# A change to a kernel

A Trainium2 kernel in raw Bass. Each change is traced through the code before it is run; then its result is given, and at the end why.

## The inputs

The reference program's inputs, by name, type and shape:

~~~text
x: float32 [12500, 64]
src: int32 [212500]
dst: int32 [212500]
edge_attr_64: float32 [212500, 64]
L0_gnn_W: float32 [64]
L1_gnn_W1_l: float32 [128, 64]
L1_gnn_b1: float32 [128]
L1_gnn_W1_r: float32 [128, 64]
L1_gnn_W2_l: float32 [64, 128]
L1_gnn_b2: float32 [64]
L1_gnn_W2_r: float32 [64, 128]
L2_gnn_W_fc: float32 [64, 64]
L2_gnn_W_fcr: float32 [64, 64]
L2_gnn_loop_W: float32 [64, 64]
L3_gnn_W: float32 [64, 64]
L3_gnn_b: float32 [64]
~~~

## The kernel

This version passes the check below. Parts that the changes do not touch are left out, as marked.

~~~python
import numpy as np
import concourse.bass as bass
from concourse import mybir
from contextlib import ExitStack
P = 128
N, F, E, HID = 12500, 64, 212500, 128
T = -(-N // P)
CH = 8
GE = CH * P
G = -(-E // GE)
SLOTS = 4
SG = 8
G2 = G // 2
B7 = 7
UT = 2 * B7
TURNS = T // UT
NBAT = T // B7
BL = 12
SB = BL * P
AT = (0, 1, 2, 4, 5)
NS = len(AT)
STEPS = NS * NBAT
HL = STEPS * SB
LEAD = HL - G2 * GE
F1, F3 = F + 1, 3 * F
D3 = 3 * F1
TW = D3 + 1
XR = 4
OHB = 4
BIG = 3.0e38
KC = 2048
LK = 11
NK = 18
KL = KC // P
FIRST = 128
PAD = 16383
BURST = 11
SEG = 4
GPK = KC // GE
GP = G // GPK
FLAT = 16512
RING, OHOT, BIGB = SLOTS * CH * TW * 2, OHB * GE * 2, 17408 * 4
WLAST = (P - 1) * 2
assert G % (2 * SG) == 0 and T % UT == 0 and 0 < LEAD and NS * SB * NBAT >= G2 * GE
assert E <= KC * P and G * GE <= KC * P and N < PAD and KC == 1 << LK and KC * P == 1 << NK
def gnn_kernel(nc, x, first_dst, dst_blk, dst_cols, src_cols, src_keys, dst_keys, ea2, w0, w1, b1, w2, b2, wfcr, wfc,
# ... lines 47 to 49 left out
    ALU = mybir.AluOpType
    ACT = mybir.ActivationFunctionType
    AX = mybir.AxisListType
    ds = bass.ds
    ctx = ExitStack()
    with ctx:
        def sb(name, shape, dt=fp32):
            return ctx.enter_context(nc.sbuf_tensor(name, shape, dt))
        def sem(name):
            return ctx.enter_context(nc.semaphore(name))
        def dram(name, shape, dt=fp32):
            return nc.dram_tensor(name, shape, dt, kind="Internal").ap()
# ... lines 62 to 73 left out
        ohf = ohs[:, 0:CH * P * 4].bitcast(fp32).rearrange("p (k e) -> p k e", k=CH)
        def part(at, n):
            return flat[:, RING + OHOT + at * 4:RING + OHOT + (at + n) * 4].bitcast(fp32)
        xs = sb("xs", [P, T, F])
        hk = sb("hk", [P, T, F])
        dcol = sb("dcol", [P, G * CH])
        idx = sb("idx", [P, G * CH], i32)
        dinv = sb("dinv", [P, T])
        has = sb("has", [P, T])
        nhas = sb("nhas", [P, T])
# ... lines 84 to 109 left out
        agg, cen, sq, hrow, lin = [batch[:, a * B7 * F:b * B7 * F].rearrange("p (t c) -> p t c", t=B7)
                                   for a, b in ((0, 3), (3, 4), (4, 5), (5, 6), (6, 8))]
# ... lines 112 to 126 left out
        scol = part(4 * KC, G * CH)
# ... lines 128 to 138 left out
        pair = ctx.enter_context(nc.psum_tensor("pair", [P, 2 * 512], fp32))
        bank = [pair[:, 0:512], pair[:, 512:1024]]
        fixed = ctx.enter_context(nc.psum_tensor("fixed", [P, 512], fp32))
        wide = ctx.enter_context(nc.psum_tensor("wide", [P, 3 * 512], fp32))
        flip = [ctx.enter_context(nc.psum_tensor(f"flip{i}", [P, 512], fp32))[:, :] for i in range(2)]
# ... lines 144 to 152 left out
        def sems(p, names):
            return {n: sem(f"{n}_{p}") for n in names.split()}
# ... lines 155 to 169 left out
        NIN = 15
        NCONST = 12 + NK - LK
        NB = BL // 2
        ND = 6
        U1 = NS * NB + ND
        U2, U4 = 4, 3
        N0, N1, N2, N3, N4 = 11, 7, 10, 15, 4
        def settle(eng):
            eng.sem_inc(s_settled, 1)
        def load_last(eng, table, t):
            return eng.value_load(lasts[table][0:1, ds(t, 1)], min_val=0, max_val=G - 1)
        def visits(eng, t, a, b, visit):
            visit(a, a + t, True)
            with eng.If(a < b):
                with eng.Fori(a, b) as g:
                    visit(g + 1, g + t + 1, False)
        def seven(tile, m, a=0, b=F):
            return tile[:, ds(m * B7, B7), a:b]
        def each(col, n=F):
            return col.unsqueeze(2).to_broadcast([P, B7, n])
        marks = {}
# ... lines 191 to 200 left out
        def _(pool):
# ... lines 202 to 221 left out
            for p in range(5):
                s = q[p]
                rows_at = landed[p // 3]
                pool.wait_ge(s_tab[p], 16 if p == 0 else 16 * NBAT)
                for g in range(G):
                    slot, st = g % SLOTS, g // SG % 2
# ... lines 228 to 239 left out
        def _(sp):
# ... lines 241 to 253 left out
            def load_stage(n, of):
                sp.dma_start(stage[:, n % 2, :], of[:, n * SG * CH:(n + 1) * SG * CH]).then_inc(staged[n % 2], 16)
            def load_ex(g):
                half, at = (0, g) if g < G2 else (1, G - 1 - g)
                sp.dma_start(exr[:, g % XR, :, 0:2 * F],
                             ex_d[half, LEAD + at * GE:LEAD + (at + 1) * GE, :].rearrange("(k p) c -> p k c", p=P)
                             ).then_inc(exl[g % XR], 16)
            sp.wait_ge(s_in, 16 * NIN)
            load_stage(0, idx)
            load_stage(1, idx)
            NL = G // SG
            for p in range(5):
# ... lines 266 to 275 left out
                for g in range(G):
# ... lines 277 to 281 left out
                    if g % SG == SG - 1:
                        n = g // SG + 2
                        if n < NL:
                            load_stage(n, sidx if p == 4 else idx)
                        elif p < 4:
                            load_stage(n - NL, sidx if p == 3 else idx)
                    if p == 3 and g + XR - 1 < G:
                        if g >= 1:
                            sp.wait_ge(s["ex_free"], g)
# ... lines 291 to 293 left out
        def _(dve):
            steps = [0]
            def link(ins):
                steps[0] += 1
                ins.then_inc(s_prep, 1)
                dve.wait_ge(s_prep, steps[0])
                return steps[0]
            V = nc.vector
            dve.wait_ge(s_const, NCONST)
            dve.wait_ge(s_in, 16 * NIN)
            def over(col):
                return col[:, :].unsqueeze(2).to_broadcast([P, T, F])
            xc = hk[:, :, :]
            link(V.tensor_reduce(has[:, :], xs[:, :, :], AX.X, ALU.add))
            link(V.tensor_scalar(has[:, :], has[:, :], 1.0 / F, None, ALU.mult))
            link(V.tensor_tensor(xc, xs[:, :, :], over(has), ALU.subtract))
            link(V.tensor_tensor(h0, xc, xc, ALU.mult))
            marks["var"] = link(V.tensor_reduce(dinv[:, :], h0, AX.X, ALU.add))
            link(V.tensor_copy(dcol[:, :], dst_i))
            link(V.tensor_copy(g0f[:, :], g0i[:, :]))
            for a in range(GPK):
                marks["below"] = link(V.tensor_scalar(below[:, a, :], thr[0:GP, :], g0f[:, a:a + 1], None, ALU.is_gt))
            dve.wait_ge(s_sq, 1)
            link(V.reciprocal(dinv[:, :], nhas[:, :]))
            link(V.tensor_tensor(xc, xc, over(dinv), ALU.mult))
            link(V.scalar_tensor_tensor(h0, xc, 0.0, w0s[:, :].unsqueeze(1).to_broadcast([P, T, F]), ALU.max, ALU.mult))
            link(V.memset(tb0[:, :, F:F1], 1.0))
            link(V.memset(tb0[:, :, F1 + F:TW:F1], 0.0))
# ... lines 322 to 328 left out
            link(V.memset(lasts[1][0:1, 0:1], 0))
            link(V.tensor_scalar(lasts[0][0:1, 1:T + 1], wide[0:1, 0:T], 1.0, -1.0, ALU.max, ALU.add))
            dve.sem_inc(s_last, 1)
            dve.wait_ge(s_din, 16)
            link(V.tensor_tensor(gate_b[:, :, 0:SB + 1], dst_b[:, :, 1:SB + 2], dst_b[:, :, 0:SB + 1], ALU.is_equal))
            marks["gate"] = link(V.tensor_scalar(gate_b[:, :, 0:SB + 1], gate_b[:, :, 0:SB + 1], -1.0, BIG, ALU.add, ALU.mult))
            dve.wait_ge(s_wz, 1)
            marks["end"] = link(V.tensor_copy(wzu[:, F:2 * F], flip[0][0:F, 0:F]))
            bv = bits.rearrange("p (b j) -> p b j", j=P)
            link(V.tensor_tensor(bv, bv, ident[:, :].unsqueeze(1).to_broadcast([P, NK - LK, P]), ALU.mult))
            link(V.tensor_reduce(sg[:, :], bv, AX.X, ALU.add))
            link(V.tensor_copy(sgm[:, 0:1], sg[:, 0:1]))
            link(V.tensor_copy(sgm[:, NK - LK:NK - LK + 1], sg[:, NK - LK - 1:NK - LK]))
            link(V.tensor_tensor(sgm[:, 1:NK - LK], sg[:, 0:NK - LK - 1], sg[:, 1:NK - LK], ALU.mult))
            dve.wait_ge(s_tab[0], 16)
            link(V.memset(pm[1], 0.0))
            def iotas(s, t, a, n):
                settle(dve)
                V.tensor_scalar(fixed[:, 0:n * P], iota[:, 0:n * P], tpos[:, ds(t, 1)], None, ALU.add).then_inc(s["step"], 1)
            def build(s, a, col):
                base = fixed[:, a % 4 * P:(a % 4 + 1) * P].unsqueeze(1).to_broadcast([P, CH, P])
                def visit(g, v, first):
                    dve.wait_ge(s["oh_free"], v + 1)
                    V.tensor_tensor(ohb[:, ds(v % OHB, 1), :, :].rearrange("p o k e -> p (o k) e"), base,
                                    col[:, ds(g * CH, CH)].unsqueeze(2).to_broadcast([P, CH, P]),
                                    ALU.is_equal).then_inc(s["oh_ready"], 1)
                return visit
            def three(terms):
                return terms.rearrange("p (a c) -> p c a", a=3)
            def column(c, t0):
                return c[:, ds(t0, B7)]
            def chain(s, base, n, ins):
                ins.then_inc(s["step"], 1)
                dve.wait_ge(s["step"], base + n)
            def norm(s, base, n, m, xv, o):
                chain(s, base, n + 1, V.tensor_reduce(mean7[:, :], xv, AX.X, ALU.add))
                settle(dve)
                chain(s, base, n + 2, V.scalar_tensor_tensor(cen[:, :, :], each(mean7[:, :]), -1.0 / F, xv, ALU.mult, ALU.add))
                chain(s, base, n + 3, V.tensor_tensor(sq[:, :, :], cen[:, :, :], cen[:, :, :], ALU.mult))
                settle(dve)
                V.tensor_reduce(var7[:, :], sq[:, :, :], AX.X, ALU.add).then_inc(s["var"], 1)
                dve.wait_ge(s["root"], m + 1)
                settle(dve)
                chain(s, base, n + 4, V.reciprocal(rs7[:, :], sd7[:, :]))
                settle(dve)
                chain(s, base, n + 5, V.scalar_tensor_tensor(o, cen[:, :, :], 0.0, each(rs7[:, :]), ALU.max, ALU.mult))
            def split(s, base, n, hv, to, w):
                settle(dve)
                chain(s, base, n + 1, V.tensor_copy(to[:, :, 0:F], hv))
                chain(s, base, n + 2, V.tensor_tensor(cen[:, :, :], hv, to[:, :, 0:F], ALU.subtract))
                settle(dve)
                chain(s, base, n + 3, V.tensor_copy(to[:, :, w:w + F], cen[:, :, :]))
                chain(s, base, n + 4, V.tensor_tensor(to[:, :, 2 * w:2 * w + F], cen[:, :, :], to[:, :, w:w + F], ALU.subtract))
            def sums_out(s, t, a, width):
                dve.wait_ge(s["sums_ready"], t + 1)
                settle(dve)
                V.tensor_reduce(agg[:, a % B7, 0:width // 3], three(bank[a % 2][:, 0:width]), AX.X, ALU.add).then_inc(
                    s["sums_used"], 1)
            s = q[0]
            with dve.Fori(0, TURNS) as i:
                ga = load_last(dve, 0, i * UT)
                for a in range(UT):
                    t, hb, a7 = i * UT + a, a // B7, a % B7
                    at = i * (2 * N0 + 4) + hb * N0 + a // 4
                    if a % 4 == 0:
                        iotas(s, t, a, min(4, UT - a))
                        dve.wait_ge(s["step"], at + 1)
                    if a7 in AT:
                        n = hb * NS + AT.index(a7)
                        st, h = i * (2 * NS) + n, n % 2
                        dve.wait_ge(f_ld[h], i * (48 * NS) + 48 * (n // 2 + 1))
                        dve.wait_ge(f_st[h], i * (16 * NS) + 16 * (n // 2))
                        dve.wait_ge(f_mm, st + 1)
                        dve.wait_ge(f_scan, st)
                        V.tensor_tensor_scan(pm[h], gate[h], eh, pm[1 - h][:, SB - 1:SB], ALU.add, ALU.max).then_inc(f_scan, 1)
                    gb = load_last(dve, 0, t + 1)
                    visits(dve, t, ga, gb, build(s, a, dcol))
                    sums_out(s, t, a, D3)
                    ga = gb
                    if a7 == B7 - 1:
                        m = i * 2 + hb
                        base = at + 1
                        dve.wait_ge(s["sums_used"], t + 3)
                        settle(dve)
                        chain(s, base, 1, V.tensor_copy(column(has, t - 6), agg[:, :, F:F1].rearrange("p b o -> p (b o)")))
                        chain(s, base, 2, V.tensor_tensor(seven(xs, m), seven(xs, m), agg[:, :, 0:F], ALU.add))
                        settle(dve)
                        norm(s, base, 2, m, seven(xs, m), seven(hk, m))
                        dve.wait_ge(s_tab[1], i * 32 + 16 * hb)
                        split(s, base, 7, seven(hk, m), tr, F)
            link(V.tensor_scalar(dinv[:, :], has[:, :], 1.0, None, ALU.max))
            link(V.reciprocal(dinv[:, :], dinv[:, :]))
            link(V.tensor_scalar(has[:, :], has[:, :], 1.0, None, ALU.min))
            link(V.tensor_scalar(nhas[:, :], has[:, :], -1.0, 1.0, ALU.mult, ALU.add))
            s1 = q[1]
            dve.wait_ge(s_carry, 32)
            with dve.Fori(0, TURNS) as i:
                ga = load_last(dve, 0, i * UT)
                for a in range(UT):
                    t, hb, a7 = i * UT + a, a // B7, a % B7
                    at = i * (2 * N1 + 4) + hb * N1 + a // 4
                    if a % 4 == 0:
                        iotas(s1, t, a, min(4, UT - a))
                        dve.wait_ge(s1["step"], at + 1)
                    if a7 in AT:
                        n = hb * NS + AT.index(a7)
                        st, h = i * (2 * NS) + n, n % 2
                        dve.wait_ge(b_ld[h], i * (64 * NS) + 64 * (n // 2 + 1))
                        dve.wait_ge(b_carry, st)
                        dve.wait_ge(b_xe, st)
                        V.tensor_tensor_scan(mx[:, ::-1], gate[h][:, ::-1], pm[h][:, ::-1],
                                             carry[:, :], ALU.add, ALU.max).then_inc(b_scan, 1)
                        dve.wait_ge(b_scan, st + 1)
                        V.tensor_copy(carry[:, :], mx[:, 0:1]).then_inc(b_carry, 1)
                    gb = load_last(dve, 0, t + 1)
                    visits(dve, t, ga, gb, build(s1, a, dcol))
                    if a7 in AT:
                        dve.wait_ge(b_mm, st + 1)
                        V.tensor_tensor(pm[h], eh, mx, ALU.subtract).then_inc(b_sub, 1)
                    sums_out(s1, t, a, F3)
                    ga = gb
                    if a7 in AT:
                        dve.wait_ge(b_ex, st + 1)
                        dve.wait_ge(s1["flip_full"], i * (2 * U1) + (hb * U1 + AT.index(a7) * NB))
                        V.tensor_tensor(xe, eh, pm[h], ALU.mult).then_inc(b_xe, 1)
                    if a7 == B7 - 1:
                        m = i * 2 + hb
                        base = at + 1
                        done = i * (2 * U1) + (hb + 1) * U1
                        dve.wait_ge(s1["sums_used"], t + 3)
                        chain(s1, base, 1, V.tensor_tensor(cat[:, :, 0:F], agg[:, :, 0:F], each(column(dinv, t - 6)), ALU.mult))
                        settle(dve)
                        V.tensor_copy(cat[:, :, F:2 * F], seven(hk, m)).then_inc(s1["cat"], 1)
                        chain(s1, base, 2, V.tensor_tensor(seven(xs, m), seven(xs, m),
                                                           b2s[:, :].unsqueeze(1).to_broadcast([P, B7, F]), ALU.add))
                        dve.wait_ge(s1["flip_free"], done + 2)
                        chain(s1, base, 3, V.tensor_tensor(seven(xs, m), seven(xs, m), lin[:, :, F:2 * F], ALU.add))
                        dve.wait_ge(s_tab[2], i * 32 + 16 * hb)
                        split(s1, base, 3, lin[:, :, 0:F], tr, F)
            s2 = q[2]
            ksteps = [0]
            loads = [0]
            turned = {j: bursts[j][1][0][0] - LK for j in range(len(bursts)) if bursts[j][0] == "turned"}
            def kstep(ins):
                ksteps[0] += 1
                ins.then_inc(k_step, 1)
            def pairs(n, m, d):
                x, y = keys[n % 2], keys[1 - n % 2]
                if m <= LK and d == m - 1:
                    xv, yv = [a.rearrange("p (u e) -> p u e", e=2 << d) for a in (x, y)]
                    lo, up = slice(0, 1 << d), slice((2 << d) - 1, (1 << d) - 1, -1)
                    ends = [(a[:, :, lo], a[:, :, up]) for a in (xv, yv)]
                else:
                    xv, yv = [a.rearrange("p (u v w) -> p u v w", v=2, w=1 << d) for a in (x, y)]
                    ends = [(a[:, :, 0, :], a[:, :, 1, :]) for a in (xv, yv)]
                (x0, x1), (y0, y1) = ends
                dve.wait_ge(k_step, ksteps[0])
                kstep(V.tensor_tensor(y0, x0, x1, ALU.min))
                kstep(V.tensor_tensor(y1, x0, x1, ALU.max))
            def flip_signs(n, b):
                dve.wait_ge(k_step, ksteps[0])
                kstep(V.tensor_scalar(keys[1 - n % 2], keys[n % 2], sgm[:, b:b + 1], None, ALU.mult))
            def burst(j, n):
                kind, rounds = bursts[j]
                if j == 0:
                    dve.wait_ge(k_in, 32)
                    k16 = keys[1].bitcast(i16)
                    kstep(V.tensor_scalar(k16[:, 1::2], src_k, float(FIRST), None, ALU.add))
                    kstep(V.tensor_copy(k16[:, 0::2], dst_k))
                    flip_signs(1, 0)
                    n = 0
                if kind != "inner":
                    loads[0] += 1
                    dve.wait_ge(k_load, 16 * loads[0])
                    n += 1
                for m, d in rounds:
                    pairs(n, m, d)
                    n += 1
                if j + 1 in turned:
                    flip_signs(n, turned[j + 1])
                    n += 1
                if j in saves:
                    marks["sorted", j] = (ksteps[0], n)
                return n
            def listed(n):
                k16 = keys[n % 2].bitcast(i16)
                dve.wait_ge(k_step, ksteps[0])
                kstep(V.tensor_scalar(src_f, k16[:, 1::2], float(-FIRST), None, ALU.add))
                kstep(V.tensor_copy(dst_f, k16[:, 0::2]))
                dve.wait_ge(k_step, ksteps[0])
                for a in range(GPK):
                    kstep(V.tensor_scalar(below[:, a, :], thr[0:GP, :], src_f[0:GP, a * GE:a * GE + 1], None, ALU.is_gt))
                marks["listed"] = ksteps[0]
            swaps, c2 = 0, 0
            ga = load_last(dve, 0, 0)
            for t in range(T):
                m, a7 = t // B7, t % B7
                if t % 4 == 0:
                    iotas(s2, t, t, min(4, T - t))
                    c2 += 1
                    dve.wait_ge(s2["step"], c2)
                gb = load_last(dve, 0, t + 1)
                visits(dve, t, ga, gb, build(s2, t, dcol))
                sums_out(s2, t, t, F3)
                ga = gb
                if a7 == B7 - 1:
                    dve.wait_ge(s2["sums_used"], t + 3)
                    chain(s2, c2, 1, V.tensor_tensor(sq[:, :, :], agg[:, :, 0:F], each(column(dinv, t - 6)), ALU.mult))
                    chain(s2, c2, 2, V.tensor_tensor(seven(xs, m), seven(xs, m), sq[:, :, :], ALU.add))
                    settle(dve)
                    norm(s2, c2, 2, m, seven(xs, m), hrow[:, :, :])
                    dve.sem_inc(s2["cat"], 1)
                    dve.wait_ge(s2["flip_free"], U2 * (m + 1) + 2)
                    chain(s2, c2, 8, V.tensor_tensor(cen[:, :, :], lin[:, :, F:2 * F], each(column(has, t - 6)), ALU.mult))
                    chain(s2, c2, 9, V.tensor_tensor(sq[:, :, :], lin[:, :, 0:F], each(column(nhas, t - 6)), ALU.mult))
                    chain(s2, c2, 10, V.tensor_tensor(seven(hk, m), cen[:, :, :], sq[:, :, :], ALU.add))
                    c2 += N2
                    marks["tail", m] = c2
                if t % SEG == SEG - 1 and t // SEG < len(bursts):
                    swaps = burst(t // SEG, swaps)
                    if t // SEG == len(bursts) - 1:
                        listed(swaps)
            dve.wait_ge(k_cp, 8)
            V.tensor_copy(sidx, dst_t).then_inc(k_idx, 1)
            dve.wait_ge(s_cnt, 2)
            link(V.tensor_scalar(lasts[1][0:1, 1:T + 1], wide[0:1, 0:T], 1.0, -1.0, ALU.max, ALU.add))
            dve.sem_inc(s_last, 1)
            s3 = q[3]
            def product(g):
                dve.wait_ge(s3["rows_ready"], g + 1)
                V.tensor_tensor(exr[:, ds(g % XR, 1), :, 2 * F:F3].rearrange("p o k c -> p (o k) c"),
                                exr[:, ds(g % XR, 1), :, 0:F].rearrange("p o k c -> p (o k) c"),
                                ring3[:, ds(g % SLOTS, 1), :, :].rearrange("p o k c -> p (o k) c"),
                                ALU.mult).then_inc(s3["slots_free"], 1)
            def build_f(a):
                base = fixed[:, a % 4 * P:(a % 4 + 1) * P].unsqueeze(1).to_broadcast([P, CH // 2, P])
                def visit(g, v, first):
                    if not first:
                        product(g)
                    for half in range(2):
                        k = half * (CH // 2)
                        dve.wait_ge(s3["oh_free"], v * 2 + (half + 1))
                        V.tensor_tensor(ohf[:, k:k + CH // 2, :], base,
                                        dcol[:, ds(g * CH + k, CH // 2)].unsqueeze(2).to_broadcast([P, CH // 2, P]),
                                        ALU.is_equal).then_inc(s3["oh_ready"], 1)
                return visit
            product(0)
            with dve.Fori(0, TURNS) as i:
                ga = load_last(dve, 0, i * UT)
                for a in range(UT):
                    t, hb, a7 = i * UT + a, a // B7, a % B7
                    at = i * (2 * N3 + 4) + hb * N3 + a // 4
                    if a % 4 == 0:
                        iotas(s3, t, a, min(4, UT - a))
                        dve.wait_ge(s3["step"], at + 1)
                    gb = load_last(dve, 0, t + 1)
                    visits(dve, t, ga, gb, build_f(a))
                    dve.wait_ge(s3["sums_ready"], t + 1)
                    settle(dve)
                    V.tensor_copy(agg[:, a7, :], bank[a % 2][:, 0:F3]).then_inc(s3["sums_used"], 1)
                    ga = gb
                    if a7 == B7 - 1:
                        m = i * 2 + hb
                        base = at + 1
                        dve.wait_ge(s3["sums_used"], t + 3)
                        chain(s3, base, 1, V.tensor_scalar(sq[:, :, :], agg[:, :, 0:F], 0.5, None, ALU.max))
                        settle(dve)
                        chain(s3, base, 2, V.reciprocal(hrow[:, :, :], sq[:, :, :]))
                        chain(s3, base, 3, V.tensor_tensor(cen[:, :, :], agg[:, :, F:2 * F], agg[:, :, 2 * F:F3], ALU.add))
                        chain(s3, base, 4, V.tensor_tensor(sq[:, :, :], cen[:, :, :], hrow[:, :, :], ALU.mult))
                        chain(s3, base, 5, V.tensor_tensor(cen[:, :, :], sq[:, :, :], seven(hk, m), ALU.add))
                        settle(dve)
                        chain(s3, base, 6, V.scalar_tensor_tensor(seven(xs, m), cen[:, :, :], 0.0, seven(xs, m), ALU.max, ALU.add))
                        settle(dve)
                        norm(s3, base, 6, m, seven(xs, m), hrow[:, :, :])
                        dve.wait_ge(s_tab[4], i * 32 + 16 * hb)
                        split(s3, base, 11, hrow[:, :, :], tw, F1)
            s4 = q[4]
            dve.wait_ge(s_last, 2)
            with dve.Fori(0, TURNS) as i:
                ga = load_last(dve, 1, i * UT)
                for a in range(UT):
                    t, hb, a7 = i * UT + a, a // B7, a % B7
                    at = i * (2 * N4 + 4) + hb * N4 + a // 4
                    if a % 4 == 0:
                        iotas(s4, t, a, min(4, UT - a))
                        dve.wait_ge(s4["step"], at + 1)
                    gb = load_last(dve, 1, t + 1)
                    visits(dve, t, ga, gb, build(s4, a, scol))
                    sums_out(s4, t, a, D3)
                    ga = gb
                    if a7 == B7 - 1:
                        m = i * 2 + hb
                        base = at + 1
                        dve.wait_ge(s4["sums_used"], t + 3)
                        chain(s4, base, 1, V.tensor_scalar(mean7[:, :], agg[:, :, F:F1].rearrange("p b o -> p (b o)"),
                                                           1.0, None, ALU.max))
                        settle(dve)
                        chain(s4, base, 2, V.reciprocal(rs7[:, :], mean7[:, :]))
                        dve.wait_ge(s4["flip_free"], i * (2 * U4) + (hb + 1) * U4 + 2)
                        chain(s4, base, 3, V.tensor_tensor(cen[:, :, :], lin[:, :, 0:F], each(rs7[:, :]), ALU.mult))
                        chain(s4, base, 4, V.tensor_tensor(seven(xs, m), seven(xs, m), cen[:, :, :], ALU.add))
        @block.scalar
        def _(act):
            S = nc.scalar
            act.dma_start(dst_b, dst_blk).then_inc(s_din, 16)
            act.wait_ge(s_const, NCONST)
            act.wait_ge(s_prep, marks["var"])
            S.activation(nhas[:, :], dinv[:, :], ACT.Sqrt, bias=epsc[:, :], scale=1.0 / F).then_inc(s_sq, 1)
            act.wait_ge(s_prep, marks["tab"])
            act.dma_start(tables[0].rearrange("(t p) c -> p t c", p=P), tb0).then_inc(s_tab[0], 16)
# ... lines 640 to 646 left out
            def load_gate(sm, h, e0):
                act.dma_start(gate[h][0:F, :], gate_d[0, e0:e0 + SB].partition_broadcast(F)).then_inc(sm, 16)
                act.dma_start(gate[h][F:P, :], gate_d[1, e0:e0 + SB].partition_broadcast(F)).then_inc(sm, 16)
            def load_f(st):
                act.dma_start(ea[st % 2], ea2[:, st * SB:(st + 1) * SB]).then_inc(f_ld[st % 2], 16)
                load_gate(f_ld[st % 2], st % 2, st * SB)
            def load_b(st):
                h, b = st % 2, STEPS - 1 - st
                act.dma_start(ea[h], ea2[:, b * SB:(b + 1) * SB]).then_inc(b_ld[h], 16)
                act.dma_start(pm[h], pm_d[b:b + 1, :, :].rearrange("o p e -> (o p) e")).then_inc(b_ld[h], 16)
                load_gate(b_ld[h], h, b * SB + 1)
            def root(s, m):
                act.wait_ge(s["var"], m + 1)
                S.activation(sd7[:, :], var7[:, :], ACT.Sqrt, bias=epsc[:, :], scale=1.0 / F).then_inc(s["root"], 1)
            def rows_of(p, m, width):
                return tables[p][m * B7 * P:(m + 1) * B7 * P, 0:width].rearrange("(t p) c -> p t c", p=P)
            s = q[0]
            load_f(0)
            for m in range(NBAT):
# ... lines 666 to 672 left out
                root(s, m)
                act.wait_ge(s["step"], m // 2 * (2 * N0 + 4) + (m % 2 + 1) * N0 + (2 + m % 2 * 2))
                act.dma_start(rows_of(1, m, F3), tr[:, :, :]).then_inc(s_tab[1], 16)
            act.dma_start(carry[0:F, :], pm[1][F:P, SB - 1:SB]).then_inc(s_carry, 16)
            act.dma_start(carry[F:P, :], pm[1][0:F, SB - 1:SB]).then_inc(s_carry, 16)
# ... lines 678 to 682 left out
            for m in range(NBAT):
# ... lines 684 to 711 left out
                for c, (a, n) in enumerate(((0, 4), (4, 3))):
                    act.wait_ge(s1["flip_full"], u0 + c + 5)
                    S.activation(lin[:, a:a + n, :].rearrange("p b j -> p (b j)"), flip[(u0 + c) % 2][:, 0:n * P],
                                 ACT.Copy).then_inc(s1["flip_free"], 1)
                act.wait_ge(s1["step"], m // 2 * (2 * N1 + 4) + (m % 2 + 1) * N1 + (2 + m % 2 * 2))
                act.dma_start(rows_of(2, m, F3), tr[:, :, :]).then_inc(s_tab[2], 16)
            s2 = q[2]
            for t in range(T):
                m = t // B7
                if t % B7 == B7 - 1:
                    root(s2, m)
                    for c, (a, n) in enumerate(((0, 4), (4, 3))):
                        act.wait_ge(s2["flip_full"], m * U2 + c + 1)
                        S.activation(hT[0:F, a * P:(a + n) * P], flip[c][0:F, 0:n * P],
                                     ACT.Copy).then_inc(s2["flip_free"], 1)
                    act.wait_ge(s_tab[3], 16 * m)
                    for c, (a, n) in enumerate(((0, 4), (4, 3))):
                        act.wait_ge(s2["flip_full"], m * U2 + c + 3)
                        S.activation(lin[:, a:a + n, :].rearrange("p b j -> p (b j)"), flip[c][:, 0:n * P],
                                     ACT.Copy).then_inc(s2["flip_free"], 1)
                    act.wait_ge(s2["flip_free"], U2 * (m + 1) + 2)
                    act.dma_start(rows_of(3, m, F), lin[:, :, 0:F]).then_inc(s_tab[3], 16)
                    act.wait_ge(s2["step"], marks["tail", m])
                j = t // SEG
                if t % SEG == SEG - 1 and j in saves:
# ... lines 737 to 750 left out
            for m in range(NBAT):
                root(s3, m)
                act.wait_ge(s3["step"], m // 2 * (2 * N3 + 4) + (m % 2 + 1) * N3 + (2 + m % 2 * 2))
                act.dma_start(rows_of(4, m, TW), tw[:, :, :]).then_inc(s_tab[4], 16)
            s4 = q[4]
            for m in range(NBAT):
                for c, (a, n) in enumerate(((0, 4), (4, 3))):
                    act.wait_ge(s4["flip_full"], m * U4 + c + 1)
                    S.activation(hT[0:F1, a * P:(a + n) * P], flip[(m * U4 + c) % 2][0:F1, 0:n * P],
                                 ACT.Copy).then_inc(s4["flip_free"], 1)
                act.wait_ge(s4["flip_full"], m * U4 + 3)
                S.activation(lin[:, :, 0:F], flip[(m * U4 + 2) % 2][:, 0:B7 * F].rearrange("p (b c) -> p b c", c=F),
                             ACT.Copy).then_inc(s4["flip_free"], 1)
                act.wait_ge(s4["step"], m // 2 * (2 * N4 + 4) + (m % 2 + 1) * N4 + (2 + m % 2 * 2))
                act.dma_start(out[:, m * B7:(m + 1) * B7, :], xs[:, m * B7:(m + 1) * B7, :]).then_inc(s_out, 16)
        @block.tensor
        def _(pe):
            M = nc.tensor.matmul
            TP = nc.tensor.transpose
# ... lines 770 to 776 left out
            def summing(s, a, width):
                def visit(g, v, first):
                    at_row = [g % SLOTS * (CH * TW * 2) + k * (TW * 2) for k in range(CH)]
                    at_one = [v % OHB * (GE * 2) + (RING + k * P * 2) for k in range(CH)]
                    pe.compute_val(at_row[0] + FLAT)
                    pe.wait_ge(s["rows_ready"], g + 1)
                    pe.compute_val(at_one[0] + (FLAT + WLAST))
                    pe.wait_ge(s["oh_ready"], v + 1)
                    for k in range(1, CH):
                        pe.compute_val(at_row[k] + FLAT)
# ... lines 787 to 794 left out
                return visit
            def credit(s, hots):
                pe.sem_inc(s["oh_free"], hots)
                pe.sem_inc(s["sums_used"], 2)
            def features(h):
                for c in range(3):
                    mm = M(wide[:, c * 512:(c + 1) * 512], wbd[:, :], ea[h][:, c * 512:(c + 1) * 512], start=True, stop=True)
                return mm
            def tile_sums(p, i, a, ga, table, visit):
                t = i * UT + a
                pe.wait_ge(q[p]["sums_used"], t + 1)
                settle(pe)
                gb = load_last(pe, table, t + 1)
                visits(pe, t, ga, gb, visit)
                width = D3 if p in (0, 4) else F3
                M(bank[a % 2][:, 0:width], zb[:, 0:P], zb[:, 0:width], start=False, stop=True).then_inc(q[p]["sums_ready"], 1)
                return gb
# ... lines 812 to 880 left out
            with pe.Fori(0, TURNS) as i:
                ga = load_last(pe, 0, i * UT)
                for a in range(UT):
                    hb = a // B7
                    ga = tile_sums(2, i, a, ga, 0, summing(s2, a, F3))
                    if a % B7 == B7 - 1:
                        pe.wait_ge(s2["cat"], i * 2 + hb + 1)
                        for c, (b, n) in enumerate(((0, 4), (4, 3))):
                            settle(pe)
                            pe.wait_ge(s2["flip_free"], i * (2 * U2) + (hb * U2 + c + 1))
                            settle(pe)
                            for k in range(n):
                                mm = TP(flip[c][0:F, k * P:(k + 1) * P], hrow[:, b + k, :], ident[:, :])
                            mm.then_inc(s2["flip_full"], 1)
                        for c, (b, n) in enumerate(((0, 4), (4, 3))):
                            pe.wait_ge(s2["flip_free"], i * (2 * U2) + (hb * U2 + c + 3))
                            settle(pe)
                            for k in range(n):
                                mm = M(flip[c][:, k * P:(k + 1) * P], hT[0:F, (b + k) * P:(b + k + 1) * P], wzu[:, :],
                                       start=True, stop=True)
                            mm.then_inc(s2["flip_full"], 1)
            pe.wait_ge(k_step, marks["listed"])
            for j in range(8):
# ... lines 904 to 916 left out
            def summing_f(a):
                def visit(g, v, first):
                    pe.wait_ge(s3["slots_free"], g + 1)
                    for k in range(CH):
                        if k % (CH // 2) == 0:
                            pe.wait_ge(s3["oh_ready"], v * 2 + (k // (CH // 2) + 1))
                        mm = M(bank[a % 2][:, 0:F3], ohf[:, k, :], exr[:, ds(g % XR, 1), k, :].rearrange("p o c -> p (o c)"),
                               start=first and k == 0, stop=False)
                        if k == 0 and not first:
                            mm.then_inc(s3["ex_free"], 1)
                        if k % (CH // 2) == CH // 2 - 1:
                            mm.then_inc(s3["oh_free"], 1)
                return visit
            with pe.Fori(0, TURNS) as i:
# ... lines 931 to 937 left out
            with pe.Fori(0, TURNS) as i:
                ga = load_last(pe, 1, i * UT)
                for a in range(UT):
                    hb = a // B7
                    ga = tile_sums(4, i, a, ga, 1, summing(s4, a, D3))
                    if a % B7 == B7 - 1:
                        u0 = hb * U4
                        pe.wait_ge(s4["sums_used"], i * UT + (a + 3))
                        for c, (b, n) in enumerate(((0, 4), (4, 3))):
                            settle(pe)
                            pe.wait_ge(s4["flip_free"], i * (2 * U4) + (u0 + c + 1))
                            settle(pe)
                            for k in range(n):
                                mm = TP(flip[(u0 + c) % 2][0:F1, k * P:(k + 1) * P], agg[:, b + k, 0:F1], ident[:, :])
                            mm.then_inc(s4["flip_full"], 1)
                        pe.wait_ge(s4["flip_free"], i * (2 * U4) + (u0 + 4))
                        settle(pe)
                        for k in range(B7):
                            mm = M(flip[u0 % 2][:, k * F:(k + 1) * F], hT[0:F1, k * P:(k + 1) * P], w3s[:, :],
                                   start=True, stop=True)
                        mm.then_inc(s4["flip_full"], 1)
def kernel(**inputs):
    import concourse.bacc as bacc
# ... lines 961 to 975 left out
    def cols(v):
        v = v.reshape(G, GE)
        v = np.concatenate([v[:G2], v[G2:, ::-1]]).reshape(G * CH, P)
        return v.T
# ... lines 980 to 1007 left out
    for name, v in arrays.items():
        arrays[name] = np.ascontiguousarray(v)
        args[name] = nc.dram_tensor(f"in_{name}", v.shape, mybir.dt.from_np(v.dtype), kind="ExternalInput").ap()
    out = nc.dram_tensor("out", (P, T, F), mybir.dt.float32, kind="ExternalOutput").ap()
# ... lines 1012 to 1015 left out
~~~

## The check

Each version is built for the chip and then run in the instruction-level simulator with its race detector on. The run must end, and the outputs must be finite and agree with the reference within bounds. A version can fail by a data race, a semaphore race, a deadlock, NaN or inf, wrong values, a read of memory that it has not written, or a refusal by the build. The simulator fills memory that was never written with NaN and refuses most reads of bytes that still belong to an earlier tile. The race detector takes semaphore waits and drains, with what follows from them, as order. Queue order serves between TensorE's matmuls and transposes, except in the row-tile case below; on another engine it does not order a compute instruction's write after an earlier compute instruction's read, whatever the distance. It also counts as data races, when nothing orders them, two engines on one PSUM bank and 32-partition quadrant, reads included; two matmuls from different row tiles of one tiling mode into one bank and quadrant; and two Pool instructions in which different Q7 cores both read or both write the same 16 partitions, the cores being counted from each operand's start partition. A wait on an engine's compute instruction covers its earlier compute instructions. Most reads of SBUF or PSUM bytes last written under another tensor's name are refused, padding included.

## Change 1, to the kernel above

~~~diff
--- before.py
+++ after.py
@@ -342,7 +342,9 @@
             link(V.tensor_tensor(sgm[:, 1:NK - LK], sg[:, 0:NK - LK - 1], sg[:, 1:NK - LK], ALU.mult))
             dve.wait_ge(s_tab[0], 16)
             link(V.memset(pm[1], 0.0))
-            def iotas(s, t, a, n):
+            def iotas(s, t, a, n, built=None):
+                if built is not None:
+                    dve.wait_ge(s["oh_ready"], built)
                 settle(dve)
                 V.tensor_scalar(fixed[:, 0:n * P], iota[:, 0:n * P], tpos[:, ds(t, 1)], None, ALU.add).then_inc(s["step"], 1)
             def build(s, a, col):
@@ -384,15 +386,20 @@
                 settle(dve)
                 V.tensor_reduce(agg[:, a % B7, 0:width // 3], three(bank[a % 2][:, 0:width]), AX.X, ALU.add).then_inc(
                     s["sums_used"], 1)
+            def hots(s, chain_steps, i, a, ga, table, visit, per=1):
+                t = i * UT + a
+                if a % 4 == 0:
+                    iotas(s, t, a, min(4, UT - a), None if a == 0 else (ga + t) * per)
+                    dve.wait_ge(s["step"], i * (2 * chain_steps + 4) + (a // B7 * chain_steps + a // 4 + 1))
+                gb = load_last(dve, table, t + 1)
+                visits(dve, t, ga, gb, visit)
+                return gb
             s = q[0]
             with dve.Fori(0, TURNS) as i:
-                ga = load_last(dve, 0, i * UT)
+                ga = hots(s, N0, i, 0, load_last(dve, 0, i * UT), 0, build(s, 0, dcol))
                 for a in range(UT):
                     t, hb, a7 = i * UT + a, a // B7, a % B7
                     at = i * (2 * N0 + 4) + hb * N0 + a // 4
-                    if a % 4 == 0:
-                        iotas(s, t, a, min(4, UT - a))
-                        dve.wait_ge(s["step"], at + 1)
                     if a7 in AT:
                         n = hb * NS + AT.index(a7)
                         st, h = i * (2 * NS) + n, n % 2
@@ -401,10 +408,9 @@
                         dve.wait_ge(f_mm, st + 1)
                         dve.wait_ge(f_scan, st)
                         V.tensor_tensor_scan(pm[h], gate[h], eh, pm[1 - h][:, SB - 1:SB], ALU.add, ALU.max).then_inc(f_scan, 1)
-                    gb = load_last(dve, 0, t + 1)
-                    visits(dve, t, ga, gb, build(s, a, dcol))
+                    if a + 1 < UT:
+                        ga = hots(s, N0, i, a + 1, ga, 0, build(s, a + 1, dcol))
                     sums_out(s, t, a, D3)
-                    ga = gb
                     if a7 == B7 - 1:
                         m = i * 2 + hb
                         base = at + 1
@@ -423,13 +429,10 @@
             s1 = q[1]
             dve.wait_ge(s_carry, 32)
             with dve.Fori(0, TURNS) as i:
-                ga = load_last(dve, 0, i * UT)
+                ga = hots(s1, N1, i, 0, load_last(dve, 0, i * UT), 0, build(s1, 0, dcol))
                 for a in range(UT):
                     t, hb, a7 = i * UT + a, a // B7, a % B7
                     at = i * (2 * N1 + 4) + hb * N1 + a // 4
-                    if a % 4 == 0:
-                        iotas(s1, t, a, min(4, UT - a))
-                        dve.wait_ge(s1["step"], at + 1)
                     if a7 in AT:
                         n = hb * NS + AT.index(a7)
                         st, h = i * (2 * NS) + n, n % 2
@@ -440,17 +443,14 @@
                                              carry[:, :], ALU.add, ALU.max).then_inc(b_scan, 1)
                         dve.wait_ge(b_scan, st + 1)
                         V.tensor_copy(carry[:, :], mx[:, 0:1]).then_inc(b_carry, 1)
-                    gb = load_last(dve, 0, t + 1)
-                    visits(dve, t, ga, gb, build(s1, a, dcol))
-                    if a7 in AT:
                         dve.wait_ge(b_mm, st + 1)
                         V.tensor_tensor(pm[h], eh, mx, ALU.subtract).then_inc(b_sub, 1)
-                    sums_out(s1, t, a, F3)
-                    ga = gb
-                    if a7 in AT:
                         dve.wait_ge(b_ex, st + 1)
                         dve.wait_ge(s1["flip_full"], i * (2 * U1) + (hb * U1 + AT.index(a7) * NB))
                         V.tensor_tensor(xe, eh, pm[h], ALU.mult).then_inc(b_xe, 1)
+                    if a7 < B7 - 1:
+                        ga = hots(s1, N1, i, a + 1, ga, 0, build(s1, a + 1, dcol))
+                    sums_out(s1, t, a, F3)
                     if a7 == B7 - 1:
                         m = i * 2 + hb
                         base = at + 1
@@ -461,6 +461,8 @@
                         V.tensor_copy(cat[:, :, F:2 * F], seven(hk, m)).then_inc(s1["cat"], 1)
                         chain(s1, base, 2, V.tensor_tensor(seven(xs, m), seven(xs, m),
                                                            b2s[:, :].unsqueeze(1).to_broadcast([P, B7, F]), ALU.add))
+                        if a + 1 < UT:
+                            ga = hots(s1, N1, i, a + 1, ga, 0, build(s1, a + 1, dcol))
                         dve.wait_ge(s1["flip_free"], done + 2)
                         chain(s1, base, 3, V.tensor_tensor(seven(xs, m), seven(xs, m), lin[:, :, F:2 * F], ALU.add))
                         dve.wait_ge(s_tab[2], i * 32 + 16 * hb)
@@ -520,17 +522,20 @@
                     kstep(V.tensor_scalar(below[:, a, :], thr[0:GP, :], src_f[0:GP, a * GE:a * GE + 1], None, ALU.is_gt))
                 marks["listed"] = ksteps[0]
             swaps, c2 = 0, 0
-            ga = load_last(dve, 0, 0)
-            for t in range(T):
-                m, a7 = t // B7, t % B7
+            def hots2(t, ga, c2):
                 if t % 4 == 0:
-                    iotas(s2, t, t, min(4, T - t))
+                    iotas(s2, t, t, min(4, T - t), None if t == 0 else ga + t)
                     c2 += 1
                     dve.wait_ge(s2["step"], c2)
                 gb = load_last(dve, 0, t + 1)
                 visits(dve, t, ga, gb, build(s2, t, dcol))
+                return gb, c2
+            ga, c2 = hots2(0, load_last(dve, 0, 0), c2)
+            for t in range(T):
+                m, a7 = t // B7, t % B7
+                if a7 < B7 - 1:
+                    ga, c2 = hots2(t + 1, ga, c2)
                 sums_out(s2, t, t, F3)
-                ga = gb
                 if a7 == B7 - 1:
                     dve.wait_ge(s2["sums_used"], t + 3)
                     chain(s2, c2, 1, V.tensor_tensor(sq[:, :, :], agg[:, :, 0:F], each(column(dinv, t - 6)), ALU.mult))
@@ -538,11 +543,14 @@
                     settle(dve)
                     norm(s2, c2, 2, m, seven(xs, m), hrow[:, :, :])
                     dve.sem_inc(s2["cat"], 1)
+                    c2 += 7
+                    if t + 1 < T:
+                        ga, c2 = hots2(t + 1, ga, c2)
                     dve.wait_ge(s2["flip_free"], U2 * (m + 1) + 2)
-                    chain(s2, c2, 8, V.tensor_tensor(cen[:, :, :], lin[:, :, F:2 * F], each(column(has, t - 6)), ALU.mult))
-                    chain(s2, c2, 9, V.tensor_tensor(sq[:, :, :], lin[:, :, 0:F], each(column(nhas, t - 6)), ALU.mult))
-                    chain(s2, c2, 10, V.tensor_tensor(seven(hk, m), cen[:, :, :], sq[:, :, :], ALU.add))
-                    c2 += N2
+                    chain(s2, c2, 1, V.tensor_tensor(cen[:, :, :], lin[:, :, F:2 * F], each(column(has, t - 6)), ALU.mult))
+                    chain(s2, c2, 2, V.tensor_tensor(sq[:, :, :], lin[:, :, 0:F], each(column(nhas, t - 6)), ALU.mult))
+                    chain(s2, c2, 3, V.tensor_tensor(seven(hk, m), cen[:, :, :], sq[:, :, :], ALU.add))
+                    c2 += N2 - 7
                     marks["tail", m] = c2
                 if t % SEG == SEG - 1 and t // SEG < len(bursts):
                     swaps = burst(t // SEG, swaps)
@@ -574,19 +582,15 @@
                 return visit
             product(0)
             with dve.Fori(0, TURNS) as i:
-                ga = load_last(dve, 0, i * UT)
+                ga = hots(s3, N3, i, 0, load_last(dve, 0, i * UT), 0, build_f(0))
                 for a in range(UT):
                     t, hb, a7 = i * UT + a, a // B7, a % B7
                     at = i * (2 * N3 + 4) + hb * N3 + a // 4
-                    if a % 4 == 0:
-                        iotas(s3, t, a, min(4, UT - a))
-                        dve.wait_ge(s3["step"], at + 1)
-                    gb = load_last(dve, 0, t + 1)
-                    visits(dve, t, ga, gb, build_f(a))
+                    if a + 1 < UT:
+                        ga = hots(s3, N3, i, a + 1, ga, 0, build_f(a + 1), 2)
                     dve.wait_ge(s3["sums_ready"], t + 1)
                     settle(dve)
                     V.tensor_copy(agg[:, a7, :], bank[a % 2][:, 0:F3]).then_inc(s3["sums_used"], 1)
-                    ga = gb
                     if a7 == B7 - 1:
                         m = i * 2 + hb
                         base = at + 1
@@ -606,17 +610,15 @@
             s4 = q[4]
             dve.wait_ge(s_last, 2)
             with dve.Fori(0, TURNS) as i:
-                ga = load_last(dve, 1, i * UT)
+                ga = hots(s4, N4, i, 0, load_last(dve, 1, i * UT), 1, build(s4, 0, scol))
                 for a in range(UT):
                     t, hb, a7 = i * UT + a, a // B7, a % B7
                     at = i * (2 * N4 + 4) + hb * N4 + a // 4
-                    if a % 4 == 0:
-                        iotas(s4, t, a, min(4, UT - a))
-                        dve.wait_ge(s4["step"], at + 1)
-                    gb = load_last(dve, 1, t + 1)
-                    visits(dve, t, ga, gb, build(s4, a, scol))
+                    if a7 < B7 - 1:
+                        ga = hots(s4, N4, i, a + 1, ga, 1, build(s4, a + 1, scol))
                     sums_out(s4, t, a, D3)
-                    ga = gb
+                    if a7 == B7 - 1 and a + 1 < UT:
+                        ga = hots(s4, N4, i, a + 1, ga, 1, build(s4, a + 1, scol))
                     if a7 == B7 - 1:
                         m = i * 2 + hb
                         base = at + 1
~~~

### Trace

**Step 1, the diff in order.**
- `iotas` gains `built`, an optional `oh_ready` wait before it rewrites PSUM tensor `fixed`.
- `hots` is new: iotas, the `step` wait, `load_last`, `visits`. It touches `fixed`, `ohb` or `ohf`, `oh_ready`, `oh_free`.
- Phase 0: tile 0's one-hots are built before the loop over a and tile a+1's before `sums_out` of a, for every a with `a + 1 < UT`.
- Phase 1: the same for a7 < 6. `sub` and `xe` move before it, and at a7 = 6 the build follows `cat` and chain 2.
- Phase 2: `hots2`; at a batch end it sits between chain 7 and the tail, and `c2` is split 7 + 3.
- Phase 3: as phase 0, with `build_f` and `per=2`.
- Phase 4: as phase 1, except that at a7 = 6 the build follows `sums_out`.

**Step 2, `built`.** Does `(ga + t) * per` count exactly the builds before tile t? `visits` starts tile t at v = ga+t, then uses v = g+t+1 for g from ga to gb-1. The last is gb+t, and the next tile starts at gb+t+1. So v runs 0,1,2,... without gaps, and ga+t builds precede tile t. With ga=8 at t=4, v=0..11 are built and the wait is 12. Phase 3 increments `oh_ready` twice per visit, hence per=2. Only DVE builds increment it, and the waited value is all issued so far, so no later increment can meet it. The overwrite of `fixed` is ordered after its readers.

**Step 3, `built=None` at a = 0.** In turn 1 `fixed` was last read by tile 13's builds. `sums_out` of tile 13 waited `sums_ready`, PE gave that after its last matmul, and PE had waited `oh_ready` for each visit. Tile 13's build runs in iteration 12, so that wait lies between. Phase starts follow the previous phase's tile 97 in the same manner.

**Step 4, `step` counts in the looped phases.** Iotas fall at a = 0,4,8,12, now issued at turn start and in iterations 3, 7, 11. Batch 0's chain is in iteration 6: two iotas came before, at = 1, base = 2. Phase 0 then uses 3..13, and ACT waits N0+2 = 13. Iotas for a=8 follow and `hots` waits 11+2+1 = 14, which matches. For a=12 it waits 15. Batch 1 has at = 11+3 = 14, base 15, ends at 26 = 2*N0+4. Phase 1's build of tile 7 before chain 3 adds no step, since 7 % 4 is 3. Phases 3 and 4 follow with N3 = 15 and N4 = 4. No count moves.

**Step 5, `step` in phase 2.** Tile 28 starts both a batch and an iota group. After chain 7, `c2 += 7`; `hots2(28)` increments once, `c2 += 1`, and waits. Chains 1..3 follow from there and `c2 += N2 - 7` adds 3. `marks["tail", m]` is the real total. Chain 7 was already waited before the iotas, so the increments are in sequence. At t = 97 the guard `t + 1 < T` omits the build.

**Step 6, does PE reach tile t+1 while DVE has not drained tile t?** `tile_sums` waits `sums_used` >= t+1 for tile t, with credit 2. For tile 5 it needs 6, thus four drains, tiles 0..3. During `hots` for tile 5 DVE has drained 0..3. PE writes bank[5%2], and tile 4 stays in bank[0], a different PSUM bank. Later DVE reads bank[0] while PE writes bank[1]; tile 6 reuses bank[0] only after drain 4. Neither deadlock nor bank conflict arises.

**Step 7, batch ends with PE work.** Phase 2: PE waits `cat` after tile 6, and `dve.sem_inc(s2["cat"], 1)` precedes `hots2(7)`. PE's transposes and matmuls then need `flip_free` from ACT. ACT needs `var` (already given), `flip_full` and the earlier table store, and only afterwards waits for the tail. So PE gets to tile 7 without DVE's tail. Phase 4: PE waits `sums_used` a+3 = 9 for a=6, met by seven drains, and `hots` follows that drain. ACT's three copies need only flips before its `step` wait. Phase 1: `cat` is incremented before the build, and the printed ACT copies to `lin` precede its step wait. PE's batch end there is left out.

**Step 8, phase 1's moved block.** `sub` needs `b_mm`, `xe` needs `b_ex` and the earlier flips. The builds for tile a were already issued and PE may run tile a on drains through a-2, so none of these needs `sums_out(a)`. Writing `pm[h]` follows the `b_scan` wait; `mx` is rewritten by the next scan after `b_ex`, which follows `sub`; `xe` is rewritten after its `flip_full` wait; `eh` is read after `b_mm`. Removing the intervening sums wait takes no ordering these operands need. `xe` is now issued before the build of a+1, so a PE that transposes before tile a+1 is served.

**Step 9, phase 0 and PE's features.** The scan of a is issued before the build of a+1, so features for the next step find `f_scan` at st+1. At turn start `hots(0)` comes before scan 0. A PE that waited on scan 0 before tile 0 could stall if tile 0 had more than four visits; the PE loop and ACT's prefetch are left out. Average visits are about 208/98+1 = 3.1, within OHB = 4. `wide` is single, and features naturally precede their scan, which points away from such a wait.

**Step 10, phase 3.** PE needs `slots_free` g+1, given by `product(g)` ahead of that visit's build. `ohf` is guarded per half by `oh_free`. Can `product` overwrite exr early? Slot g%4 was read for g-4; SP loads g only after `ex_free` >= g-3, when PE has begun g-3. Whether `rows_ready` includes `exl` is left out, but the protocol counts g and does not use the tile drain. Tile t+1 needs drains through t-1 only, so `hots` before the copy makes progress. The PE loop there is left out, and the DVE chain needs no flips.

**Step 11, buffers across the earlier build.** `agg` is written only by `sums_out`; in phase 4 the next batch's first drain still comes after the wait on `flip_free`, hence after PE's transposes. The phase 2 `burst` runs with one-hots in flight, but these lie in the ring area's OHOT part, while `part` starts after `RING + OHOT`. ACT's key loads follow tail m, already given before the burst. `keys` definitions are left out. `load_last` at t+1 reads index 98 at most, which `lasts[0][0:1, 1:T + 1]` holds.

**Step 12, weighing.** No printed line gives a fault. The riskiest new access is the write of `fixed` with tile t-1's builds possibly in flight, closed by `dve.wait_ge(s["oh_ready"], built)`. The remaining risk is a hang from the unseen PE and ACT order in phases 0 and 1. The differing placements per phase fit where PE waits at batch ends. The forecast is a pass.

Verdict before the run: it passes the check (chance of passing: 84 in 100).

### Result

The version passed the check. It also gave the right result on a Trainium2 chip.

## Why change 1 passed

A near version failed with a data race:

~~~text
RaceCondition: Single-core race (core 0)
READ(fixed) without proper synchronization with prior op WRITE(fixed) which is DVE instruction #1827, but this READ is only synchronized with DVE instructions through #1826.
Prior Instruction I-34399 : DVE TensorScalarPtr out=[dt.float32@fixed_set:[[512, 128], [1, 512]]] in=[dt.float32@iota_set:[[512, 128], [1, 512]], dt.float32@tpos_set+28:[[98, 128], [1, 1]]] op0=AluOpType.add reverse0=False op1=AluOpType.bypass reverse1=False apply_transpose=False is_tensor_scalar_addr=False is_scalar_tensor_tensor=False is_tensor_tensor_scan=False negate_second_output=False  update:S[step_2]++1
[cut]
~~~

From that version to this one:

~~~diff
--- before.py
+++ after.py
@@ -544,11 +544,12 @@
                     norm(s2, c2, 2, m, seven(xs, m), hrow[:, :, :])
                     dve.sem_inc(s2["cat"], 1)
+                    c2 += 7
                     if t + 1 < T:
                         ga, c2 = hots2(t + 1, ga, c2)
                     dve.wait_ge(s2["flip_free"], U2 * (m + 1) + 2)
-                    chain(s2, c2, 8, V.tensor_tensor(cen[:, :, :], lin[:, :, F:2 * F], each(column(has, t - 6)), ALU.mult))
-                    chain(s2, c2, 9, V.tensor_tensor(sq[:, :, :], lin[:, :, 0:F], each(column(nhas, t - 6)), ALU.mult))
-                    chain(s2, c2, 10, V.tensor_tensor(seven(hk, m), cen[:, :, :], sq[:, :, :], ALU.add))
-                    c2 += N2
+                    chain(s2, c2, 1, V.tensor_tensor(cen[:, :, :], lin[:, :, F:2 * F], each(column(has, t - 6)), ALU.mult))
+                    chain(s2, c2, 2, V.tensor_tensor(sq[:, :, :], lin[:, :, 0:F], each(column(nhas, t - 6)), ALU.mult))
+                    chain(s2, c2, 3, V.tensor_tensor(seven(hk, m), cen[:, :, :], sq[:, :, :], ALU.add))
+                    c2 += N2 - 7
                     marks["tail", m] = c2
                 if t % SEG == SEG - 1 and t // SEG < len(bursts):
~~~

In phase 2 the count `c2` is kept in Python, and `hots2` now runs in the middle of a batch's chain. This matters where the next tile also begins an iota group, as at t = 27 with tile 28. Seven iotas and three batches of ten steps give `c2` = 37. Chains 1 to 7 bring `step` to 44. `c2 += 7` sets the count to 44, so `hots2` waits for 45, which only the new iotas can supply.

The near version left `c2` at 37, so `dve.wait_ge(s2["step"], c2)` asked for 38, already met by the first chain step. The one-hot build could then read `fixed` unordered after its write. The message shows this: the writer is the DVE add with `tpos_set+28` updating `S[step_2]`, and the READ is synchronized only through #1826, not #1827. The read is likely the first build of tile 28.

Its tail waits still matched, since the count had gained the iota: 38 + 8 = 46. The old kernel issued the iotas after `c2 += N2`, so the count was already full.

The deciding rule comes from the check and the message: queue order on DVE does not order the read after the write. The Trainium skill's Vector engine page likewise says the DRAIN does not make a same-engine read-after-write safe. This version also gave the right result on the chip.

The trace in hindsight. Step 5 decided it: it advances the count by 7, lets the iotas add one, and sees that the chain's increments come before the wait. Step 12 instead ranks the `oh_ready` guard on rewriting `fixed` as riskiest; the near version's fault was the wait after that rewrite.

Step 11 is false in "`agg` is written only by `sums_out`": phase 3 writes it with `V.tensor_copy(agg[:, a7, :], bank[a % 2][:, 0:F3])`. Its phase 4 conclusion stands.

Steps 7 to 10 rested partly on left-out PE, ACT and SP lines, and step 9 on a guess about PE's order. The pass settles, for this input, that no hang arises in phases 0, 1 and 3.

To carry over. When work that increments a semaphore is moved into the middle of a counted chain on the same semaphore, recount the expected value at the insertion point, especially where the moved work increments only on some trips, so that its wait can be met only by its own increment.
